# Chunked causal linear attention with layer norms and token-shift channel mixing

A Trainium2 kernel in raw Bass, and a series of changes to it. Each change is traced through the code, then its result is given.

The kernel walks the sequence in chunks of 128 tokens for four batches, with static first and last steps and a `Fori` over pairs of chunks between them. SP loads and stores chunks, PE does the matmuls and transposes into PSUM, ACT copies out and evaluates the activations, the Vector engine does statistics, masks and residuals, and Pool turns the statistics into the scales and biases of the layer norms and computes some low parts of split operands and the output sum. Some buffers, such as `x_in` and `x2_tok`, exist twice and alternate by chunk parity, while the statistics buffers `mv0`, `mv1` and `mv2` exist once. Counting semaphores order the engines, and in the chunk steps each threshold is a multiple of the chunk number plus a constant.

## The inputs

The reference program's inputs, by name, type and shape:

~~~text
L0_attn_x: float32 [4, 1024, 256]
L0_attn_Wq: float32 [256, 256]
L0_attn_bq: float32 [256]
L0_attn_Wk: float32 [256, 64]
L0_attn_bk: float32 [64]
L0_attn_Wv: float32 [256, 64]
L0_attn_bv: float32 [64]
L0_attn_Wc: float32 [64, 64]
L0_attn_We: float32 [64, 64]
L0_attn_Wo: float32 [256, 256]
L0_attn_bo: float32 [256]
L0_attn_gamma: float32 [256]
L0_attn_beta: float32 [256]
L0_ffn_W_r: float32 [256, 256]
L0_ffn_W_k: float32 [256, 256]
L0_ffn_W_v: float32 [256, 256]
L0_ffn_mu_r: float32 [256]
L0_ffn_mu_k: float32 [256]
~~~

## The kernel

This version passes the check below. Parts that the changes do not touch are left out, as marked.

~~~python
from contextlib import ExitStack
import numpy as np
import concourse.bass as bass
from concourse import mybir
P = 128
ALU = mybir.AluOpType
ACT = mybir.ActivationFunctionType
F32 = mybir.dt.float32
F32R = mybir.dt.float32r
AX_X = mybir.AxisListType.X
LN_EPS = 1e-5
DEN_EPS = 1e-6
def build(nc, x, wq, bq, wk, bk, wv, bv, wc, we, wo, bo, gamma, beta, w_r, w_k, w_v, mu_r, mu_k, out):
    NB, S, D = x.shape
    NC = S // P
    KD = D // P
    G, HD = 4, 16
    KV = G * HD
    HALF = P // 2
    T = NB * P
    assert D == 256 and NB == 4 and KV == wk.shape[1] and NC % 2 == 0
    def chunk_at(dram, start):
        return dram.rearrange("b t d -> b (t d)")[:, bass.ds(start, P * D)].rearrange("b (t d) -> t b d", d=D)
    with ExitStack() as ctx:
        def sb(name, *shape):
            return ctx.enter_context(nc.sbuf_tensor(name, [P, *shape], F32))
        def parts(name, *shape):
            return [ctx.enter_context(nc.sbuf_tensor(f"{name}_{part}", [P, *shape], F32R)) for part in ("high", "low")]
        def sem(name):
            return ctx.enter_context(nc.semaphore(name))
        def bank(name):
            return ctx.enter_context(nc.psum_tensor(name, [P, 512], F32))
# ... lines 33 to 41 left out
        spread_r = ctx.enter_context(nc.sbuf_tensor("spread_r", [P, 2, P], F32R))
        row_mask = sb("row_mask", 2)
        neg_one, nbias0, neg_mean0, neg_mean2 = sb("neg_one", NB), sb("nbias0", NB), sb("neg_mean0", NB), sb("neg_mean2", NB)
        neg_half, ln_eps = sb("neg_half", NB), sb("ln_eps", NB)
        ones64, wait_carrier = sb("ones64", P), sb("wait_carrier", 1)
        wc_in, we_in = sb("wc_in", 64), sb("we_in", 64)
# ... lines 48 to 57 left out
        xb_tok = [sb(f"xb_tok{i}", NB, D) for i in range(2)]
        stats0, mv0, rstd0 = sb("stats0", NB, 6), sb("mv0", NB, 2), sb("rstd0", NB)
        aT = sb("aT", KD, T)
        qf = [sb(f"qf{i}", 2, T) for i in range(2)]
# ... lines 62 to 69 left out
        denT, den, rden, rdenT, rden_bc = sb("denT", T), sb("den", NB, 16), sb("rden", NB, 16), ctx.enter_context(nc.sbuf_tensor("rdenT", [P, T], F32R)), sb("rden_bc", 2, T)
# ... lines 71 to 76 left out
        stats1, mv1, rstd1 = sb("stats1", NB, 6), sb("mv1", NB, 2), sb("rstd1", NB)
        stats2, mv2, rstd2, nbias2 = sb("stats2", NB, 6), sb("mv2", NB, 2), sb("rstd2", NB), sb("nbias2", NB)
        zT = sb("zT", KD, NB, P + 1)
        relu_k, k_act = sb("relu_k", 2, T), sb("k_act", T)
        tanh_r, out_tok = sb("tanh_r", 2, 512), sb("out_tok", NB, D)
        def flat(t):
            names = "abcd"[:len(t.shape) - 1]
            return t[:] if len(names) == 1 else t[:].rearrange(f"p {' '.join(names)} -> p ({' '.join(names)})")
        def view(t, start, *shape):
            part = flat(t)[:, start:start + int(np.prod(shape))]
            names = "abcd"[:len(shape)]
            return part.rearrange(f"p ({' '.join(names)}) -> p {' '.join(names)}", **dict(zip(names, shape)))
# ... lines 89 to 105 left out
        pool_link, bias_lhs = sem("pool_link"), sem("bias_lhs")
        s_st0, s_rs0, s_a, s_xb, s_ab = sem("stats0_done"), sem("rstd0_done"), sem("a_ready"), sem("xbeta_ready"), sem("abo_ready")
        s_aT_ps, s_aT = sem("aT_ps"), sem("aT_ready")
        s_q_ps, s_nq, s_eq, s_qf = sem("q_ps"), sem("negq"), sem("expq"), sem("qf_ready")
# ... lines 110 to 116 left out
        s_xkh, s_xkl, s_xrh, s_xrl, s_kah, s_kal = (
            sem("xk_high"), sem("xk_low"), sem("xr_high"), sem("xr_low"), sem("kact_high"), sem("kact_low"))
        s_nb0 = sem("nbias0_ready")
        wo_high, weights_low = sem("wo_high"), sem("weights_low")
        s_rT_ps, s_rT, s_rb_ps, s_rb = sem("rdenT_ps"), sem("rdenT_ready"), sem("rdenbc_ps"), sem("rdenbc_ready")
        s_sc, s_pr, s_o, s_oT = sem("scores_ps"), sem("probs_ready"), sem("o_ps"), sem("oT_ready")
        s_y_ps, s_y, s_st1, s_rs1, s_t, s_x2 = (
            sem("y_ps"), sem("y_ready"), sem("stats1_done"), sem("rstd1_done"), sem("t_ready"), sem("x2_ready"))
        s_st2, s_rs2, s_nb, s_z = sem("stats2_done"), sem("rstd2_done"), sem("nbias2_ready"), sem("z_ready")
        s_zT_ps, s_zcar, s_zT, s_dz, s_xk, s_xr = (
            sem("zT_ps"), sem("zshift_ready"), sem("zT_ready"), sem("dz_ready"), sem("xk_ready"), sem("xr_ready"))
        s_k_ps, s_rl, s_ka, s_r_ps, s_th, s_v_ps, s_gt, s_out = (
            sem("k_ps"), sem("relu_ready"), sem("kact_ready"), sem("r_ps"), sem("tanh_ready"), sem("v_ps"),
            sem("gated_ready"), sem("out_ready"))
        first = lambda c: isinstance(c, int) and c == 0
        within = lambda c: not isinstance(c, int) or c < NC
        def steps(eng, step, finale):
            step(0, 0, False)
            step(1, 1, True)
            with eng.Fori(0, NC // 2 - 2) as pair:
                step(2 * pair + 2, 0, True)
                step(2 * pair + 3, 1, True)
            step(NC - 2, 0, True)
            finale(NC - 1, 1)
# ... lines 141 to 146 left out
        q_loads += [(bq_col[32 * g:32 * g + 32, :], bq[64 * g:64 * g + 64].rearrange("(a m) -> m a", a=2)) for g in range(G)]
        ffn_loads = [(dst[:], w.rearrange("(k p) n -> p k n", p=P))
                     for w, dst in ((w_r, ffn_in[0]), (w_k, ffn_in[1]), (w_v, ffn_in[2]))]
        row_loads = [(dst[:], v.partition_broadcast(P)) for v, dst in ((bo, bo_bc), (beta, beta_bc), (gamma, gamma_bc))]
        row_loads += [(wo_sb[32 * g:32 * g + 32, :, :], wo[64 * g:64 * g + 64, :].rearrange("(a m) n -> m a n", a=2))
                      for g in range(G)]
        row_loads += [(dst[:], v.rearrange("(k p) -> p k", p=P)) for v, dst in ((mu_r, mu_r_col), (mu_k, mu_k_col))]
        KV_IN, Q_IN, FFN_IN, ROWS_IN = (16 * len(part) for part in (kv_loads, q_loads, ffn_loads, row_loads))
        @block.sync
        def _(sp):
            sp.sem_inc(out_stored, 16)
            def load(n, p):
                sp.dma_start(x_in[p][:], chunk_at(x, n * P * D)).then_inc(x_loaded[p], 16)
            def load_ahead(c, p):
                sp.wait_ge(s_xb, c + 1)
                sp.wait_ge(s_a, 4 * c + 4)
                load(c + 2, p)
            def store(m):
                sp.wait_ge(s_out, 2 * m + 3)
                sp.dma_start(chunk_at(out, m * P * D), out_tok[:]).then_inc(out_stored, 16)
            load(0, 0)
            with nc.allow_non_contiguous_dma(reason="bias and mixing vectors, one element a partition"):
                for dst, src in kv_loads:
                    sp.dma_start(dst, src).then_inc(kv_in, 16)
                load(1, 1)
                for dst, src in ffn_loads:
                    sp.dma_start(dst, src).then_inc(ffn_w_in, 16)
                for dst, src in row_loads:
                    sp.dma_start(dst, src).then_inc(rows_in, 16)
            load_ahead(0, 0)
            with sp.Fori(0, NC // 2 - 2) as pair:
                for i, p in ((1, 1), (2, 0)):
                    load_ahead(2 * pair + i, p)
                    store(2 * pair + i - 1)
            load_ahead(NC - 3, 1)
            for m in range(NC - 4, NC - 1):
                store(m)
            for i in range(2):
                sp.wait_ge(s_out, 2 * NC + i)
                sp.dma_start(chunk_at(out, (NC - 1) * P * D)[:, 2 * i:2 * i + 2, :],
                             out_tok[:, 2 * i:2 * i + 2, :]).then_inc(out_stored, 16)
            sp.wait_ge(out_stored, 16 * NC + 32)
        @block.gpsimd
        def _(pool):
            links = [0]
            def link(ins):
                links[0] += 1
                ins.then_inc(pool_link, 1)
                pool.wait_ge(pool_link, links[0])
            def rstd(dst, mv, eps, stats_done, stats_value, done, value):
                pool.wait_ge(stats_done, stats_value)
                nc.gpsimd.tensor_tensor(dst[:], mv[:, :, 1], eps[:], ALU.add).then_inc(done, 1)
                pool.wait_ge(done, value)
                nc.gpsimd.tensor_tensor(dst[:], dst[:], neg_half[:], ALU.pow).then_inc(done, 1)
            def scale_and_bias(dst, neg_mean, nbias, mv, stats_done, done, bias_done, n):
                pool.wait_ge(stats_done, 8 * n + 8)
                nc.gpsimd.tensor_tensor(neg_mean[:], mv[:, :, 0], neg_one[:], ALU.mult).then_inc(bias_done, 1)
                rstd(dst, mv, ln_eps, stats_done, 8 * n + 8, done, 2 * n + 1)
                pool.wait_ge(done, 2 * n + 2)
                pool.wait_ge(bias_done, 2 * n + 1)
                nc.gpsimd.tensor_tensor(nbias[:], neg_mean[:], dst[:], ALU.mult).then_inc(bias_done, 1)
            def norm_x(n):
                scale_and_bias(rstd0, neg_mean0, nbias0, mv0, s_st0, s_rs0, s_nb0, n)
            def add_beta(n, p):
                if not isinstance(n, int) or n >= 2:
                    pool.wait_ge(s_x2, 4 * n - 4)
                nc.gpsimd.tensor_tensor(xb_tok[p][:], x_in[p][:], beta_bc[:].unsqueeze(1).to_broadcast([P, NB, D]),
                                        ALU.add).then_inc(s_xb, 1)
            def split_a(n):
                pool.wait_ge(s_aTh, 2 * n + 2)
                nc.gpsimd.tensor_tensor(aT_p[1][:], aT[:], aT_p[0][:].bitcast(F32), ALU.subtract).then_inc(s_aTl, 1)
            def split_o(c):
                pool.wait_ge(s_oTh, c + 1)
                for a in range(2):
                    nc.gpsimd.tensor_tensor(oT_p[1][:, a], oT[:, a], oT_p[0][:, a].bitcast(F32), ALU.subtract).then_inc(s_oTl, 1)
            def add_bo(c, p):
                pool.wait_ge(s_a, 4 * c + 4)
                if not isinstance(c, int) or c >= 2:
                    pool.wait_ge(s_y, 2 * c - 2)
                nc.gpsimd.tensor_tensor(abo_tok[p][:], a_tok[:], bo_bc[:].unsqueeze(1).to_broadcast([P, NB, D]),
                                        ALU.add).then_inc(s_ab, 1)
            def first_norm(m):
                rstd(rstd1, mv1, ln_eps, s_st1, 8 * m + 8, s_rs1, 2 * m + 1)
            def second_norm(m):
                scale_and_bias(rstd2, neg_mean2, nbias2, mv2, s_st2, s_rs2, s_nb, m)
            def denominator_terms(c, p):
                pool.wait_ge(s_ks, 4 * c + 4)
                pool.wait_ge(s_qf, 2 * c + 2)
                nc.gpsimd.tensor_tensor(prod[:], qf[p][:], ksum[:].unsqueeze(1).to_broadcast([P, 2, T]),
                                        ALU.mult).then_inc(s_prod, 1)
            def finish(m, p):
                pool.wait_ge(out_stored, 16 * m + 16)
                for i in range(2):
                    pool.wait_ge(s_gt, 2 * m + i + 2)
                    nc.gpsimd.tensor_tensor(out_tok[:, 2 * i:2 * i + 2, :],
                                            gated[:, i].rearrange("p (b d) -> p b d", b=2),
                                            x2_tok[p][:, 2 * i:2 * i + 2, :], ALU.add).then_inc(s_out, 1)
            def next_state(n, p):
                pool.wait_ge(s_dS, n + 1)
                if not first(n):
                    pool.wait_ge(s_next, n)
                nc.gpsimd.tensor_tensor(state[1 - p][:, :, 0, :], state[p][:, :, 0, :], dstate[:, :, 1, :],
                                        ALU.add).then_inc(s_next, 1)
            def step(c, p, mix):
                if mix:
                    first_norm(c - 1)
                split_a(c + 1)
                if mix:
                    second_norm(c - 1)
                add_bo(c + 1, 1 - p)
                add_beta(c + 1, 1 - p)
                denominator_terms(c + 1, 1 - p)
                split_o(c)
                next_state(c + 1, 1 - p)
                if within(c + 2):
                    norm_x(c + 2)
                if mix:
                    finish(c - 1, 1 - p)
            def finale(c, p):
                first_norm(c - 1)
                second_norm(c - 1)
                split_o(c)
                first_norm(c)
                second_norm(c)
                finish(c - 1, 1 - p)
                finish(c, p)
# ... lines 273 to 278 left out
            link(nc.gpsimd.affine_select(out=head_ones[:], in_=head_ones[:], compare_op=ALU.is_ge, fill=0.0, base=15,
                                         pattern=[[16, 32]], channel_multiplier=-1))
            link(nc.gpsimd.memset(ln_eps[:], LN_EPS))
            link(nc.gpsimd.memset(neg_one[:], -1.0))
            nc.gpsimd.memset(neg_half[:], -0.5).then_inc(pool_const, 1)
            pool.wait_ge(pool_const, 1)
            for t in (zT, state[0], denT):
                nc.gpsimd.memset(t[:], 0.0)
# ... lines 287 to 291 left out
            for u in range(2):
                half = causal[HALF * u:HALF * u + HALF, :]
                link(nc.gpsimd.affine_select(out=half, in_=half, compare_op=ALU.is_ge, fill=0.0, base=0,
                                             pattern=[[1, HALF]], channel_multiplier=-1))
            link(nc.gpsimd.memset(head_rep[:], 1.0))
# ... lines 297 to 311 left out
            split_a(0)
            pool.wait_ge(rows_in, ROWS_IN)
            add_bo(0, 0)
            add_beta(0, 0)
            pool.wait_ge(wo_high, 1)
            nc.gpsimd.tensor_tensor(wo_p[1][:], wo_sb[:], wo_p[0][:].bitcast(F32), ALU.subtract).then_inc(weights_low, 1)
            denominator_terms(0, 0)
            next_state(0, 0)
            steps(pool, step, finale)
        @block.tensor
        def _(pe):
            mm, tr = nc.tensor.matmul, nc.tensor.transpose
            def product(out, lhs, rhs, first_k, last_k):
                mm(out, lhs[0], rhs[0], start=first_k, stop=False)
                mm(out, lhs[0], rhs[1], start=False, stop=False)
                return mm(out, lhs[1], rhs[0], start=False, stop=last_k)
            def transpose_a(n):
                pe.wait_ge(s_a, 4 * n + 4)
                if not first(n):
                    pe.wait_ge(s_ks, 4 * n)
                for k in range(KD):
                    for b in range(NB):
                        last = tr(ps_x[k][:, b * P:(b + 1) * P], a_tok[:, b, k * P:(k + 1) * P], ident[:])
                    last.then_inc(s_aT_ps, 1)
            def queries(n, a):
                if a == 0:
                    pe.wait_ge(s_aTl, n + 1)
                for k in range(KD):
                    last = product(ps_x[a][:, :], [w[:, k, a, :] for w in wq_p], [t[:, k, :] for t in aT_p],
                                   k == 0, k == KD - 1)
                last.then_inc(s_q_ps, 1)
            def keys_values(n, bank):
                for b in range(NB):
                    for k in range(KD):
                        last = mm(bank[:, b * P:(b + 1) * P], aT[:, k, b * P:(b + 1) * P], wkv_sb[:, k, :],
                                  start=(k == 0), stop=(k == KD - 1))
                last.then_inc(s_kv_ps, 1)
            def out_projection(m, i, banks):
                if i == 0:
                    pe.wait_ge(s_oTl, 2 * m + 2)
                if banks is ps_w:
                    pe.wait_ge(s_gt, 2 * m + 1)
                for b in (2 * i, 2 * i + 1):
                    for a in range(2):
                        last = product(banks[i][:, (b % 2) * D:(b % 2 + 1) * D], [t[:, a, b, :, :] for t in oT_p],
                                       [w[:, a, :] for w in wo_p], a == 0, a == 1)
                last.then_inc(s_y_ps, 1)
            def key_sums(n):
                pe.wait_ge(s_kf, 2 * n + 2)
                if not first(n):
                    pe.wait_ge(s_rb, 2 * n)
                for b in range(NB):
                    last = tr(ps_x[0][:, b * P:(b + 1) * P], kf[:, b * G:(b + 1) * G, :, :], ident[:])
                last.then_inc(s_kT_ps, 1)
                for b in range(NB):
                    last = mm(ps_x[1][:, b * P:(b + 1) * P], kf[:, b * G:(b + 1) * G, :, :], tri[:], start=True, stop=True)
                last.then_inc(s_ks_ps, 1)
            def state_increments(n):
                pe.wait_ge(s_kf, 2 * n + 2)
                pe.wait_ge(s_kv, 5 * n + 3)
                if not first(n):
                    pe.wait_ge(s_pr, 8 * n)
                for b in range(NB):
                    last = mm(ps_z[1][:, b * P:(b + 1) * P], kf[:, b * G:(b + 1) * G, :, :], v_half[:, b, :, :],
                              start=True, stop=True)
                last.then_inc(s_dS_ps, 1)
            def scores(c, p, b):
                if b == 0:
                    pe.wait_ge(s_kT, 2 * c + 2)
                    pe.wait_ge(s_dS, c + 1)
                    if not first(c):
                        pe.wait_ge(s_oT, 2 * c)
                else:
                    pe.wait_ge(s_pr, 8 * c + 2 * b)
                for pair in range(2):
# ... lines 387 to 399 left out
            def from_state(c, p, b, u):
                t0 = b * P + HALF * u
                mm(ps_y[u][:, b * P:(b + 1) * P], state[p][:, b, u, :], qf[p][:, :, t0:t0 + HALF], start=(b == 0),
                   stop=False, skip_group_check=True)
# ... lines 404 to 418 left out
            def denominators(c):
                pe.wait_ge(s_prod, c + 1)
                if not first(c):
                    pe.wait_ge(s_y, 2 * c)
                for a in range(2):
                    last = mm(ps_w[0][32 * a:32 * a + 32, :], head_ones[:], prod[:, a, :], start=True, stop=True)
                last.then_inc(s_den_ps, 1)
            def denominators_by_token(c, mix):
                if mix:
                    pe.wait_ge(s_zT, 2 * c)
                pe.wait_ge(s_denT, c + 1)
                for b in range(NB):
                    last = tr(ps_w[1][:, b * P:(b + 1) * P], denT[:, b * P:(b + 1) * P], ident[:])
                last.then_inc(s_dtok_ps, 1)
            def reciprocals(c):
                pe.wait_ge(s_rden, c + 1)
                for b in range(NB):
                    last = tr(ps_w[0][0:32, b * P:(b + 1) * P], rden_parts[:, b, :, :], ident[:])
                last.then_inc(s_rT_ps, 1)
            def spread_reciprocals(c):
                if c != NC - 1 if isinstance(c, int) else True:
                    pe.wait_ge(s_kv, 5 * c + 7)
                pe.wait_ge(s_rT, c + 1)
                for a in range(2):
                    mm(ps_x[a][:, :], spread_r[0:32, a, :], rdenT[0:32, :], start=True, stop=True).then_inc(s_rb_ps, 1)
            def transpose_z(m, c):
                pe.wait_ge(s_z, 4 * m + 4)
                if c is None:
                    pe.wait_ge(s_gt, 2 * m + 1)
                else:
                    pe.wait_ge(s_denT, c + 1)
                for k in range(KD):
                    for b in range(NB):
                        last = tr(ps_w[k][:, b * P:(b + 1) * P], z_tok[:, b, k * P:(k + 1) * P], ident[:])
                    last.then_inc(s_zT_ps, 1)
            def mix_k(m, c):
                pe.wait_ge(s_xkl, 2 * m + 2)
                if c is not None:
                    pe.wait_ge(s_rT, c + 1)
                for n in range(2):
                    for k in range(KD):
                        last = product(ps_w[n][:, :], [w[:, k, n * P:(n + 1) * P] for w in wk_p],
                                       [t[:, k, :, :] for t in xk_p], k == 0, k == KD - 1)
                    last.then_inc(s_k_ps, 1)
            def mix_r(m, c):
                pe.wait_ge(s_xrl, 2 * m + 2)
                if c is None:
                    pe.wait_ge(s_th, 2 * m)
                elif c == NC - 1 if isinstance(c, int) else False:
                    pe.wait_ge(s_rb, 2 * c + 2)
                else:
                    pe.wait_ge(s_ks, 4 * c + 8)
                for b in range(NB):
# ... lines 472 to 476 left out
            def mix_v(m):
                pe.wait_ge(s_kal, 2 * m + 2)
                for b in range(NB):
                    for k in range(KD):
                        last = product(ps_w[b // 2][:, (b % 2) * D:(b % 2 + 1) * D],
                                       [t[:, k, b * P:(b + 1) * P] for t in ka_p], [w[:, k, :] for w in wv_p],
                                       k == 0, k == KD - 1)
                    if b % 2:
                        last.then_inc(s_v_ps, 1)
# ... lines 486 to 581 left out
        def _(act):
            def copy(dst, src, **kw):
                return nc.scalar.activation(dst, src, ACT.Copy, **kw)
            def a_out(n):
                for k in range(KD):
                    act.wait_ge(s_aT_ps, 2 * n + k + 1)
                    copy(aT[:, k, :], ps_x[k][:, :]).then_inc(s_aT, 1)
                for k in range(KD):
                    act.wait_ge(s_aT, 2 * n + k + 1)
                    copy(aT_p[0][:, k, :], aT[:, k, :]).then_inc(s_aTh, 1)
            def queries_out(n):
                for a in range(2):
                    act.wait_ge(s_q_ps, 2 * n + a + 1)
                    nc.scalar.activation(eq[:, a, :], ps_x[a][:, :], ACT.Relu, bias=neg_bq[:, a:a + 1],
                                         scale=-1.0).then_inc(s_nq, 1)
            def queries_exp(n):
                for a in range(2):
                    act.wait_ge(s_nq, 2 * n + a + 1)
                    nc.scalar.activation(eq[:, a, :], eq[:, a, :], ACT.Exp, scale=-1.0).then_inc(s_eq, 1)
            def keys(n):
                act.wait_ge(s_kv, 5 * n + 1)
                nc.scalar.activation(ek[:], kb[:], ACT.Exp).then_inc(s_ek, 1)
            def key_sums(n):
# ... lines 605 to 607 left out
                act.wait_ge(s_ks_ps, n + 1)
                if not first(n):
                    act.wait_ge(s_carry, n)
                for b in range(NB):
# ... lines 612 to 615 left out
            def denominators(c):
                act.wait_ge(s_den_ps, c + 1)
                copy(denT[0:64, :], ps_w[0][0:64, :]).then_inc(s_denT, 1)
            def reciprocals(c):
                act.wait_ge(s_rT_ps, c + 1)
                copy(rdenT[0:32, :], ps_w[0][0:32, :]).then_inc(s_rT, 1)
            def spread_reciprocals(c):
                for a in range(2):
                    act.wait_ge(s_rb_ps, 2 * c + a + 1)
                    copy(rden_bc[:, a, :], ps_x[a][:, :]).then_inc(s_rb, 1)
            def split_o(c):
                act.wait_ge(s_oT, 2 * c + 2)
                copy(oT_p[0][:], oT[:]).then_inc(s_oTh, 1)
            def split_x(m, x, high, ready, done):
                act.wait_ge(ready, 2 * m + 2)
                copy(high[:], x[:]).then_inc(done, 1)
            for_k, for_r = (xk, xk_p[0], s_xk, s_xkh), (xr, xr_p[0], s_xr, s_xrh)
            def normalise_x(n, p):
                act.wait_ge(x_loaded[p], 8 * n + (16 if p == 0 else 8))
                act.wait_ge(s_rs0, 2 * n + 2)
                act.wait_ge(s_nb0, 2 * n + 2)
                act.wait_ge(s_aT_ps, 2 * n)
                act.wait_ge(s_ab, n)
                for b in range(NB):
                    nc.scalar.activation(a_tok[:, b, :], x_in[p][:, b, :], ACT.Identity, bias=nbias0[:, b:b + 1],
                                         scale=rstd0[:, b:b + 1]).then_inc(s_a, 1)
            def step(c, p, mix):
                a_out(c + 1)
# ... lines 644 to 676 left out
            def normalise_z(m, p):
                act.wait_ge(s_rs2, 2 * m + 2)
                act.wait_ge(s_nb, 2 * m + 2)
                for b in range(NB):
                    nc.scalar.activation(z_tok[:, b, :], x2_tok[p][:, b, :], ACT.Identity, bias=nbias2[:, b:b + 1],
                                         scale=rstd2[:, b:b + 1]).then_inc(s_z, 1)
            def shift_z(m):
                copy(zT[:, :, :, 0], zT[:, :, :, P]).then_inc(s_zcar, 1)
                act.wait_ge(s_zcar, m + 1)
                if not first(m):
                    act.wait_ge(s_xr, 2 * m)
                for k in range(KD):
                    act.wait_ge(s_zT_ps, 2 * m + k + 1)
                    copy(zT[:, k, :, 1:P + 1], ps_w[k][:, :].rearrange("p (b t) -> p b t", b=NB)).then_inc(s_zT, 1)
            def channel(m):
                for n in range(2):
                    act.wait_ge(s_k_ps, 2 * m + n + 1)
                    nc.scalar.activation(relu_k[:, n, :], ps_w[n][:, :], ACT.Relu).then_inc(s_rl, 1)
                    act.wait_ge(s_rl, 2 * m + n + 1)
                    nc.scalar.activation(ka_p[0][:, n, :], relu_k[:, n, :], ACT.Square).then_inc(s_kah, 1)
                act.wait_ge(s_out, 2 * m + 1)
                for i in range(2):
                    act.wait_ge(s_r_ps, 2 * m + i + 1)
                    nc.scalar.activation(tanh_r[:, i, :], ps_x[i][:, :], ACT.Tanh, scale=0.5).then_inc(s_th, 1)
            with nc.allow_non_contiguous_dma(reason="bias and mixing vectors, one element a partition"):
                for dst, src in q_loads:
                    act.dma_start(dst, src).then_inc(q_in, 16)
            act.wait_ge(prep_ps, 1)
            copy(wcT[0:64, :], ps_z[0][0:64, 0:64])
            copy(wkvT[0:64, :, :].rearrange("p i n -> p (i n)"), ps_z[1][0:64, :]).then_inc(prep_sb, 1)
            act.wait_ge(prep_ps, 2)
            copy(cewe[0:64, :], ps_z[0][0:64, 128:128 + KV]).then_inc(prep_sb, 1)
            a_out(0)
            act.wait_ge(prep_ps, 3)
            copy(wkv_sb[:].rearrange("p k n -> p (k n)"), ps_y[1][:, 0:256])
            copy(bkv_bc[:], ps_y[1][:, 256:384]).then_inc(prep_sb, 1)
            act.wait_ge(q_in, Q_IN)
            for k in range(KD):
                last = copy(wq_p[0][:, k, :, :].rearrange("p a (g m) -> p a g m", g=G),
                            wq_in[:, k, :].rearrange("p (g a m) -> p a g m", g=G, a=2))
            last.then_inc(wq_ready, 1)
            keys(0)
            act.wait_ge(dve_const, 1)
            queries_out(0)
            queries_exp(0)
            act.wait_ge(prep_ps, 4)
            copy(wr_p[0][:].rearrange("p k n -> p (k n)"), ps_w[1][:, :])
            copy(wk_p[0][:].rearrange("p k n -> p (k n)"), ps_y[0][:, :])
            copy(wv_p[0][:].rearrange("p k n -> p (k n)"), ps_y[1][:, :], scale=0.5).then_inc(prep_sb, 1)
            act.wait_ge(rows_in, ROWS_IN)
            copy(wo_p[0][:], wo_sb[:]).then_inc(wo_high, 1)
            act.wait_ge(pool_const, 2)
            key_sums(0)
            steps(act, step, finale)
        @block.vector
        def _(dve):
            V = nc.vector
            for t in (*v_pad, v_half, ksum_carry):
                V.memset(t[:], 0.0)
            V.memset(ones64[:], 1.0).then_inc(s_gt, 1)
            def row_stats(src, stats, mv, done, c):
                for b in range(NB):
                    V.bn_stats(stats[:, b, :], src[:, b, :]).then_inc(done, 1)
                dve.wait_ge(done, 8 * c + NB)
                V.memset(wait_carrier[:], 0.0)
                for b in range(NB):
                    V.bn_aggr(mv[:, b, :], stats[:, b, :]).then_inc(done, 1)
            def norm_x(c, p):
                dve.wait_ge(x_loaded[p], 8 * c + (16 if p == 0 else 8))
                if not first(c):
                    dve.wait_ge(s_nb0, 2 * c)
                row_stats(x_in[p], stats0, mv0, s_st0, c)
            def norm_x_scale(c, p):
                dve.wait_ge(s_st0, 8 * c + 8)
                dve.wait_ge(s_rs0, 2 * c + 2)
                if not first(c):
                    dve.wait_ge(s_aT_ps, 2 * c)
                    dve.wait_ge(s_ab, c)
                for b in range(NB):
                    V.tensor_scalar(a_tok[:, b, :], x_in[p][:, b, :], mv0[:, b, 0:1], rstd0[:, b:b + 1], ALU.subtract,
                                    ALU.mult).then_inc(s_a, 1)
            def keys_values(n, p, bank):
                dve.wait_ge(s_kv_ps, n + 1)
                kv = bank[:, :].rearrange("p (b n) -> p b n", b=NB)
                bias = bkv_bc[:].unsqueeze(1).to_broadcast([P, NB, 2 * KV])
                V.tensor_tensor(kb[:], kv[:, :, 0:KV], bias[:, :, 0:KV], ALU.add).then_inc(s_kv, 1)
                V.tensor_tensor(v_tok[:], kv[:, :, KV:2 * KV], bias[:, :, KV:2 * KV], ALU.add).then_inc(s_kv, 1)
                dve.wait_ge(s_kv, 5 * n + 2)
                V.tensor_copy(v_half[:, :, 1, :], v_tok[:])
                V.tensor_copy(v_half[0:HALF, :, 0, :], v_tok[0:HALF]).then_inc(s_kv, 1)
                dve.wait_ge(s_ek, n + 1)
                V.tensor_scalar(ek[:], ek[:], 1.0, None, ALU.min).then_inc(s_ekm, 1)
                dve.wait_ge(s_ekm, n + 1)
                for j in range(2):
                    V.scalar_tensor_tensor(out=kf[:, :, j, :], in0=kb[:].rearrange("p b (g d) -> p (b g) d", d=HD),
                                           scalar=1.0, in1=ek[:].rearrange("p b (g d) -> p (b g) d", d=HD),
                                           op0=ALU.add, op1=ALU.max).then_inc(s_kf, 1)
                for j in range(2):
                    V.tensor_copy(v_pad[p][:, j, :, :, j, :].rearrange("p b g d -> p (b g) d"),
                                  v_tok[:].rearrange("p b (g d) -> p (b g) d", d=HD)).then_inc(s_kv, 1)
            def queries(n, p):
                for a in range(2):
                    dve.wait_ge(s_eq, 2 * n + a + 1)
                    V.scalar_tensor_tensor(out=qf[p][:, a, :], in0=ps_x[a][:, :], scalar=bq_1[:, a:a + 1],
                                           in1=eq[:, a, :], op0=ALU.add, op1=ALU.max).then_inc(s_qf, 1)
            def add_residual(m, p, i, banks):
                if i == 0:
                    dve.wait_ge(s_ab, m + 1)
                dve.wait_ge(s_y_ps, 2 * m + i + 1)
                V.tensor_tensor(y_tok[:, 2 * i:2 * i + 2, :], banks[i][:, :].rearrange("p (b d) -> p b d", b=2),
                                abo_tok[p][:, 2 * i:2 * i + 2, :], ALU.add).then_inc(s_y, 1)
                if i == 1:
                    dve.wait_ge(s_y, 2 * m + 2)
                    row_stats(y_tok, stats1, mv1, s_st1, m)
            def state_increment(c):
                dve.wait_ge(s_dS_ps, c + 1)
                if not first(c):
                    dve.wait_ge(s_next, c)
                V.tensor_tensor(dstate[:].rearrange("p b u (g j d) -> p (b u g) j d", g=G, j=2),
                                ps_z[1][:, :].rearrange("p (r d) -> p r d", d=HD).unsqueeze(2).to_broadcast([P, 32, 2, HD]),
                                head_rep[:].rearrange("p r (g j d) -> p (r g) j d", g=G, j=2),
                                ALU.mult).then_inc(s_dS, 1)
            def mask(c, b):
                if not (first(c) and b < 2):
                    dve.wait_ge(s_o, 4 * c + b - 1)
                if b == 1 and not first(c):
                    dve.wait_ge(s_oTl, 2 * c)
                for z in range(2):
                    dve.wait_ge(s_sc, 16 * c + 4 * b + z + 3)
                    V.tensor_tensor(probs[:, b % 2, z, :].rearrange("p (r s) -> p r s", s=HALF),
                                    ps_z[z][:, :].rearrange("p (r s) -> p r s", s=HALF),
                                    causal[:].unsqueeze(1).to_broadcast([P, 8, HALF]), ALU.mult).then_inc(s_pr, 1)
            def second_residual(m, p):
                dve.wait_ge(s_st1, 8 * m + 8)
                for b in range(NB):
                    V.scalar_tensor_tensor(out=t_tok[:, b, :], in0=y_tok[:, b, :], scalar=mv1[:, b, 0:1], in1=gamma_bc[:],
                                           op0=ALU.subtract, op1=ALU.mult).then_inc(s_t, 1)
                dve.wait_ge(s_rs1, 2 * m + 2)
                dve.wait_ge(s_xb, m + 1)
                if not first(m):
                    dve.wait_ge(s_out, 2 * m - 1)
                for b in range(NB):
                    dve.wait_ge(s_t, 4 * m + b + 1)
                    V.scalar_tensor_tensor(out=x2_tok[p][:, b, :], in0=t_tok[:, b, :], scalar=rstd1[:, b:b + 1],
                                           in1=xb_tok[p][:, b, :], op0=ALU.mult, op1=ALU.add).then_inc(s_x2, 1)
            def second_stats(m, p):
                dve.wait_ge(s_x2, 4 * m + 4)
                if not first(m):
                    dve.wait_ge(s_nb, 2 * m)
                row_stats(x2_tok[p], stats2, mv2, s_st2, m)
            def reciprocal(c):
                dve.wait_ge(s_dtok_ps, c + 1)
                V.tensor_scalar(den[:].rearrange("p b (a n) -> p b a n", a=2),
                                ps_w[1][:, :].rearrange("p (b a n) -> p b a n", b=NB, a=4)[:, :, 0:2, 0:8],
                                DEN_EPS, None, ALU.add).then_inc(s_den, 1)
                dve.wait_ge(s_den, c + 1)
                V.reciprocal(rden[:], den[:]).then_inc(s_rparts, 1)
                dve.wait_ge(s_rparts, 2 * c + 1)
                V.tensor_copy(rden_parts[:, :, 0, :].bitcast(F32R), rden[:]).then_inc(s_rparts, 1)
                dve.wait_ge(s_rparts, 2 * c + 2)
                V.tensor_tensor(rden_parts[:, :, 1, :], rden[:], rden_parts[:, :, 0, :], ALU.subtract).then_inc(s_rden, 1)
            def middle_state(n, p):
                dve.wait_ge(s_dS, n + 1)
                if not first(n):
                    dve.wait_ge(s_next, n)
                V.tensor_tensor(state[p][:, :, 1, :], state[p][:, :, 0, :], dstate[:, :, 0, :], ALU.add).then_inc(s_mid, 1)
            def divide(c):
                dve.wait_ge(s_o, 4 * c + 4)
                dve.wait_ge(s_rb, 2 * c + 2)
                for u in range(2):
                    V.tensor_tensor(oT[:, :, :, u, :], ps_y[u][:, :].rearrange("p (b a s) -> p a b s", b=NB, a=2),
                                    rden_bc[:].rearrange("p a (b u s) -> p a b u s", b=NB, u=2)[:, :, :, u, :],
                                    ALU.mult).then_inc(s_oT, 1)
            def token_difference(m):
                dve.wait_ge(s_zT, 2 * m + 2)
                now, before = zT[:, :, :, 1:P + 1], zT[:, :, :, 0:P]
                V.tensor_tensor(dz[:], now.rearrange("p k b t -> p (k b) t"), before.rearrange("p k b t -> p (k b) t"),
                                ALU.subtract).then_inc(s_dz, 1)
            def token_shift(m, dst, mu, done):
                dve.wait_ge(s_dz, m + 1)
                for k in range(KD):
                    V.scalar_tensor_tensor(out=dst[:, k], in0=dz[:, k * NB:(k + 1) * NB, :], scalar=mu[:, k:k + 1],
                                           in1=zT[:, k, :, 0:P], op0=ALU.mult, op1=ALU.add).then_inc(done, 1)
            def split_x(m, x, x_p, high_done, done):
                dve.wait_ge(high_done, m + 1)
                for k in range(KD):
                    V.tensor_tensor(x_p[1][:, k], x[:, k], x_p[0][:, k].bitcast(F32), ALU.subtract).then_inc(done, 1)
            for_k, for_r = (xk, mu_k_col, s_xk), (xr, mu_r_col, s_xr)
            low_k, low_r = (xk, xk_p, s_xkh, s_xkl), (xr, xr_p, s_xrh, s_xrl)
            def square_k(m):
                for i in range(2):
                    dve.wait_ge(s_rl, 2 * m + i + 1)
                    if not first(m) or i:
                        dve.wait_ge(s_kal, 2 * m + i)
                    V.tensor_tensor(k_act[:], relu_k[:, i], relu_k[:, i], ALU.mult).then_inc(s_ka, 1)
                    dve.wait_ge(s_ka, 2 * m + i + 1)
                    dve.wait_ge(s_kah, 2 * m + i + 1)
                    V.tensor_tensor(ka_p[1][:, i], k_act[:], ka_p[0][:, i].bitcast(F32), ALU.subtract).then_inc(s_kal, 1)
            def gate(m):
                dve.wait_ge(s_out, 2 * m + 1)
                for i in range(2):
                    dve.wait_ge(s_th, 2 * m + i + 1)
                    dve.wait_ge(s_v_ps, 2 * m + i + 1)
                    V.scalar_tensor_tensor(out=gated[:, i, :], in0=tanh_r[:, i, :], scalar=1.0, in1=ps_w[i][:, :],
                                           op0=ALU.add, op1=ALU.mult).then_inc(s_gt, 1)
            def step(c, p, mix):
                mask(c, 0)
# ... lines 884 to 943 left out
            dve.wait_ge(q_in, Q_IN)
            V.tensor_scalar(neg_bq[:], bq_col[:], -1.0, None, ALU.mult)
            V.tensor_scalar(bq_1[:], bq_col[:], 1.0, None, ALU.add).then_inc(dve_const, 1)
            dve.wait_ge(dve_const, 1)
            norm_x_scale(0, 0)
            dve.wait_ge(kv_in, KV_IN)
            for i in range(2):
                last = V.tensor_scalar(bkv_lhs[0:64, i, :], ones64[0:64, :], bkv_col[0:64, i:i + 1], None, ALU.mult)
            last.then_inc(bias_lhs, 1)
            norm_x(1, 1)
# ... lines 954 to 969 left out
            V.scalar_tensor_tensor(out=wv_p[1][:].rearrange("p k n -> p (k n)"), in0=ps_y[1][:, :], scalar=0.5,
                                   in1=wv_p[0][:].bitcast(F32).rearrange("p k n -> p (k n)"), op0=ALU.mult,
                                   op1=ALU.subtract).then_inc(weights_low, 1)
            dve.wait_ge(rows_in, ROWS_IN)
# ... lines 974 to 976 left out
_INS = ['L0_attn_x', 'L0_attn_Wq', 'L0_attn_bq', 'L0_attn_Wk', 'L0_attn_bk', 'L0_attn_Wv', 'L0_attn_bv', 'L0_attn_Wc',
        'L0_attn_We', 'L0_attn_Wo', 'L0_attn_bo', 'L0_attn_gamma', 'L0_attn_beta', 'L0_ffn_W_r', 'L0_ffn_W_k',
        'L0_ffn_W_v', 'L0_ffn_mu_r', 'L0_ffn_mu_k']
def kernel(**inputs):
# ... lines 981 to 986 left out
    for name in _INS:
        a = _np.ascontiguousarray(inputs[name])
        arrays[f"in_{name}_dram"] = a
        args.append(nc.dram_tensor(f"in_{name}_dram", a.shape, _mybir.dt.from_np(a.dtype), kind="ExternalInput").ap())
    args.append(nc.dram_tensor("out_dram", inputs['L0_attn_x'].shape, _mybir.dt.float32, kind="ExternalOutput").ap())
# ... lines 992 to 995 left out
~~~

## The check

Each version is built for the chip and then run in the instruction-level simulator with its race detector on. The run must end, and the outputs must be finite and agree with the reference within bounds. A version can fail by a data race (a PSUM bank conflict among them), a semaphore race, a deadlock, NaN or inf, wrong values, a read of memory that it has not written, or a refusal by the build. The simulator fills memory that was never written with NaN and refuses most reads of bytes that still belong to an earlier tile.

## Change 1, to the kernel above

~~~diff
--- before.py
+++ after.py
@@ -198,15 +198,17 @@
                 nc.gpsimd.tensor_tensor(dst[:], mv[:, :, 1], eps[:], ALU.add).then_inc(done, 1)
                 pool.wait_ge(done, value)
                 nc.gpsimd.tensor_tensor(dst[:], dst[:], neg_half[:], ALU.pow).then_inc(done, 1)
-            def scale_and_bias(dst, neg_mean, nbias, mv, stats_done, done, bias_done, n):
-                pool.wait_ge(stats_done, 8 * n + 8)
-                nc.gpsimd.tensor_tensor(neg_mean[:], mv[:, :, 0], neg_one[:], ALU.mult).then_inc(bias_done, 1)
-                rstd(dst, mv, ln_eps, stats_done, 8 * n + 8, done, 2 * n + 1)
-                pool.wait_ge(done, 2 * n + 2)
-                pool.wait_ge(bias_done, 2 * n + 1)
-                nc.gpsimd.tensor_tensor(nbias[:], neg_mean[:], dst[:], ALU.mult).then_inc(bias_done, 1)
+            def negative_mean(dst, mv, rstd_, nbias, half, rstd_done, rstd_value, done, value):
+                if half == 0:
+                    nc.gpsimd.tensor_tensor(dst[:], mv[:, :, 0], neg_one[:], ALU.mult).then_inc(done, 1)
+                else:
+                    pool.wait_ge(rstd_done, rstd_value)
+                    pool.wait_ge(done, value)
+                    nc.gpsimd.tensor_tensor(nbias[:], dst[:], rstd_[:], ALU.mult).then_inc(done, 1)
             def norm_x(n):
-                scale_and_bias(rstd0, neg_mean0, nbias0, mv0, s_st0, s_rs0, s_nb0, n)
+                rstd(rstd0, mv0, ln_eps, s_st0, 8 * n + 8, s_rs0, 2 * n + 1)
+                for half in range(2):
+                    negative_mean(neg_mean0, mv0, rstd0, nbias0, half, s_rs0, 2 * n + 2, s_nb0, 2 * n + 1)
             def add_beta(n, p):
                 if not isinstance(n, int) or n >= 2:
                     pool.wait_ge(s_x2, 4 * n - 4)
@@ -228,7 +230,9 @@
             def first_norm(m):
                 rstd(rstd1, mv1, ln_eps, s_st1, 8 * m + 8, s_rs1, 2 * m + 1)
             def second_norm(m):
-                scale_and_bias(rstd2, neg_mean2, nbias2, mv2, s_st2, s_rs2, s_nb, m)
+                rstd(rstd2, mv2, ln_eps, s_st2, 8 * m + 8, s_rs2, 2 * m + 1)
+                for half in range(2):
+                    negative_mean(neg_mean2, mv2, rstd2, nbias2, half, s_rs2, 2 * m + 2, s_nb, 2 * m + 1)
             def denominator_terms(c, p):
                 pool.wait_ge(s_ks, 4 * c + 4)
                 pool.wait_ge(s_qf, 2 * c + 2)
~~~

The change splits `scale_and_bias` into `rstd` followed by two `negative_mean` calls, so that the negated mean is computed after the reciprocal deviation. Two things are to be checked: whether the later reads of `mv0` and `mv2` stay between their writing and their overwriting by `row_stats`, and whether each `nbias` product waits for its own chunk's `rstd_` and negated mean.

`row_stats` raises its semaphore eight times a chunk, four times by `bn_stats` and four by `bn_aggr`. `rstd` waits for 8 * n + 8 before anything else, so the `negative_mean` read issued behind it finds chunk n's `mv0` or `mv2` fully written. Before overwriting `mv0`, `norm_x(c, p)` waits for `s_nb0` at 2 * c, which is the `nbias0` product of chunk c - 1. That product is issued only after `pool.wait_ge(done, value)` saw 2 * c - 1, the completed read for `neg_mean0`. The variance read ended earlier, because `pow` waits for the `ALU.add`. `second_stats(m)` waits for `s_nb` at 2 * m, which covers `mv2` by the same counts on `s_nb` and `s_rs2`.

For `half` 1, `pool.wait_ge(rstd_done, rstd_value)` asks for 2 * n + 2. Two increments a chunk make that the `pow` of chunk n. `pool.wait_ge(done, value)` asks for 2 * n + 1: earlier chunks leave 2 * n, so the missing one is chunk n's own negated mean. Both factors of `nbias` are finished and belong to the same chunk.

Verdict: it passes the check.

Result: the version passed the check.

## Change 2, on top of change 1

~~~diff
--- before.py
+++ after.py
@@ -825,8 +825,6 @@
                                            in1=xb_tok[p][:, b, :], op0=ALU.mult, op1=ALU.add).then_inc(s_x2, 1)
             def second_stats(m, p):
                 dve.wait_ge(s_x2, 4 * m + 4)
-                if not first(m):
-                    dve.wait_ge(s_nb, 2 * m)
                 row_stats(x2_tok[p], stats2, mv2, s_st2, m)
             def reciprocal(c):
                 dve.wait_ge(s_dtok_ps, c + 1)
~~~

The change removes the wait on `s_nb` in `second_stats`, in the version where `second_norm` computes `rstd2` before `neg_mean2`. Two things are to be checked: whether the Pool read of `mv2` for `neg_mean2` has completed before Pool reaches `first_norm` of the next chunk, and whether the `s_rs1` wait in `second_residual` orders that read before the next `bn_aggr` into `mv2`.

For chunk m - 1, `second_norm` issues `rstd`, then `negative_mean` with `half` 0, which reads `mv2[:, :, 0]` and raises `s_nb` to 2 * m - 1. With `half` 1 Pool stops at `pool.wait_ge(rstd_done, rstd_value)` for `s_rs2` at 2 * m and at `pool.wait_ge(done, value)` for `s_nb` at 2 * m - 1. It issues the `nbias2` product only after the mean has been read. The variance read ended before that, since `pow` waits for `s_rs2` at 2 * m - 1. `first_norm(m)` opens Pool's next `step` or its `finale`, or follows `second_norm(c - 1)` in that `finale`, so both reads are complete before it is issued.

`first_norm(m)` brings `s_rs1` to 2 * m + 2 with its `pow`. `second_residual(m)` waits for that count before the four products that bring `s_x2` to 4 * m + 4, and `second_stats(m)` waits for those before `row_stats`. For m = 1 the order is `s_nb` at 1, `s_rs1` at 4, `s_x2` at 8, then the new `bn_aggr` into `mv2`. The write follows both Pool reads.

Verdict: it passes the check.

Result: the version passed the check.

## Change 3, on top of change 2

~~~diff
--- before.py
+++ after.py
@@ -747,8 +747,6 @@
                     V.bn_aggr(mv[:, b, :], stats[:, b, :]).then_inc(done, 1)
             def norm_x(c, p):
                 dve.wait_ge(x_loaded[p], 8 * c + (16 if p == 0 else 8))
-                if not first(c):
-                    dve.wait_ge(s_nb0, 2 * c)
                 row_stats(x_in[p], stats0, mv0, s_st0, c)
             def norm_x_scale(c, p):
                 dve.wait_ge(s_st0, 8 * c + 8)
~~~

The change removes the wait on `s_nb0` in the Vector engine's `norm_x`, in the version where Pool computes `neg_mean0` after `rstd0`. Two things are to be checked: whether a wait ahead of `norm_x(1, 1)` covers chunk 0's read of `mv0` for `neg_mean0`, and whether in later steps that read precedes the next chunk's `bn_aggr` into `mv0`.

`norm_x_scale(0, 0)` waits for `s_st0` at 8 and `s_rs0` at 2. In the version it starts from, Pool's `norm_x(0)` issues `rstd` first: its `ALU.add` takes `s_rs0` to 1 and its `ALU.pow` to 2. Only behind them does `negative_mean` with `half` 0 read `mv0[:, :, 0]` and raise `s_nb0` to 1. From there to `norm_x(1, 1)` the Vector engine waits for `kv_in`, then `x_loaded[1]` at 16, filled by `load(1, 1)`, which SP issues without a wait on Pool. `row_stats` adds `s_st0` at 12, raised by its own `bn_stats`.

So `pow` completes, the Vector engine runs on, and `V.bn_aggr(mv[:, b, :], stats[:, b, :])` for chunk 1 may write `mv0` while Pool still reads chunk 0's mean. The architecture page of the Trainium skill says engines synchronise only through semaphores, and none covers this read.

In later steps, a chunk n of 4 or more is loaded after `store(n - 4)` has waited for a `finish` that Pool issues behind `norm_x(n - 1)`. That ordering does not reach chunk 1, whose write races.

Verdict: it fails with a data race.

Result: the version failed with a data race.

~~~text
RaceCondition: Single-core race (core 0)
WRITE(mv0) without proper synchronization with prior op READ(mv0) which is Pool instruction #19, but this WRITE is only synchronized with Pool instructions through #18.
Prior Instruction I-184 :  PL TensorTensor out=[dt.float32@neg_mean0_set:[[4, 128], [1, 4]]] in=[dt.float32@mv0_set:[[8, 128], [2, 4]], dt.float32@neg_one_set:[[4, 128], [1, 4]]] op=AluOpType.mult  update:S[nbias0_ready]++1
Current Instruction I-3212 : DVE BNStatsAggregate out=[dt.float32@mv0_set:[[8, 128], [1, 2]]] in=[dt.float32@stats0_set:[[24, 128], [1, 6]]]  update:S[stats0_done]++1
~~~
